# Dropout, matmul and layernorm kernel re-blocked from 21 blocks of 3×128 rows to 16 blocks of 4×126 rows, with a 128-row final tile and a padded output

A Trainium2 kernel in raw Bass, reviewed for correctness before it was run.

## The reference

~~~python
import numpy as np
import jax
import jax.numpy as jnp
def _softmax(x, axis=-1):
    return jax.nn.softmax(x, axis=axis)
def _gelu(x):
    return jax.nn.gelu(x, approximate=True)
def _silu(x):
    return jax.nn.silu(x)
def _sigmoid(x):
    return jax.nn.sigmoid(x)
def _layernorm(x, axis=-1, eps=1e-05):
    m = jnp.mean(x, axis=axis, keepdims=True)
    v = jnp.var(x, axis=axis, keepdims=True)
    return (x - m) / jnp.sqrt(v + eps)
def _scatter_add(tgt, idx, src, axis=0):
    return tgt.at[idx].add(src)
def _segment_sum(src, seg, n):
    return jax.ops.segment_sum(src, seg, n)
kernel_name = 'mk_adj_resnorm_d1_adj_r2_853fbe'
def setup_inputs(seed: int=0):
    np.random.seed(seed)
    _w = jnp.asarray
    def _rec_inputs():
        import jax
        import jax.numpy as jnp
        _gk = jax.random.key(seed)
        x = -0.000929 + 1 * jax.random.normal(jax.random.fold_in(_gk, 1), (8192, 64), jnp.float32)
        _a = jax.random.bernoulli(jax.random.fold_in(_gk, 2), 0.00195312, (8192, 8192))
        _a = jnp.logical_or(_a, jnp.swapaxes(_a, -1, -2))
        _a = jnp.logical_or(_a, jnp.eye(8192, dtype=bool))
        _af = _a.astype(jnp.float32)
        _af = _af * jax.random.uniform(jax.random.fold_in(_gk, 3), (8192, 8192), jnp.float32, 0.05, 1)
        adj = _af
        return (x, adj)
    x, adj = _rec_inputs()
    def _L0_gnn_setup():
        import jax, jax.numpy as jnp
        import numpy as np
        P_DROP = 0.1
        key = jax.random.key(seed)
        k1, k2, k3 = jax.random.split(key, 3)
        N, D = (8192, 64)
        x = jax.random.normal(k1, (N, D), dtype=jnp.float32)
        adj = jax.random.uniform(k2, (N, N), dtype=jnp.float32)
        u = jax.random.uniform(k3, (N, D), dtype=jnp.float32)
        return {'x': x, 'adj': adj, 'u': u}
    _L0_gnn_all = _L0_gnn_setup()
    _L0_gnn_in = {k: v for k, v in _L0_gnn_all.items() if k in ('u',)}
    del _L0_gnn_all
    return {'x': x, 'adj': adj, 'L0_gnn_u': _L0_gnn_in['u']}
def reference(x, adj, L0_gnn_u):
    import jax
    import jax.numpy as jnp
    def _L0_gnn_ref(x, adj, u):
        import jax, jax.numpy as jnp
        import numpy as np
        P_DROP = 0.1
        keep = (u >= P_DROP).astype(x.dtype)
        x_drop = x * keep / (1.0 - P_DROP)
        return jnp.matmul(adj, x_drop)
    x = _layernorm(x + _L0_gnn_ref(x, adj, L0_gnn_u), axis=-1)
    return x
_drawn_inputs = setup_inputs
def setup_inputs(seed=0):
    import zlib
    import numpy as np
    out = dict(_drawn_inputs(seed))
    spreads = {}
    factors = {}
    for name, (base, spread) in spreads.items():
        noise = np.random.default_rng([zlib.crc32(name.encode()), seed]).standard_normal(out[name].shape)
        drawn = base * np.exp(spread * noise) if base else spread * noise
        out[name] = jnp.asarray(drawn.astype(out[name].dtype))
    for name, factor in factors.items():
        out[name] = (out[name] * factor).astype(out[name].dtype)
    return out
~~~

## The kernel before

This version passed the check below.

~~~python
from contextlib import ExitStack
from concourse import bass, mybir
P = 128
N = 8192
D = 64
CHUNKS = N // P
TILES = 2
PAIRS = CHUNKS // TILES
DMA = 16
ROWS = P
GROUPS = 3
WIDTH = GROUPS * ROWS
BLOCKS = (CHUNKS - 1) // GROUPS
PAIR = TILES * WIDTH
SLOT_PAIRS = [(0, 11), (11, 22), (22, 32)]
SLOTS = len(SLOT_PAIRS)
SLOT = max(q1 - q0 for q0, q1 in SLOT_PAIRS) * PAIR
PARTS = [(0, 0, 6), (0, 6, 11), (1, 11, 17), (1, 17, 22), (2, 22, 26), (2, 26, 29), (2, 29, 31), (2, 31, 32)]
IN_SLOT = [sum(part[0] == s for part in PARTS) for s in range(SLOTS)]
FINAL = [(0, 8), (8, 16), (16, 22), (22, 26), (26, 29), (29, 31), (31, 32)]
P_DROP = 0.1
EPS = 1e-5
def dropout_matmul_layernorm(nc, x, u, adj, adj_final, out):
    fp32 = mybir.dt.float32
    ALU = mybir.AluOpType
    x_dram = x.rearrange("(p c) d -> p (c d)", p=P)
    u_dram = u.rearrange("(p c) d -> p (c d)", p=P)
    out_dram = out.rearrange("(p g) d -> p (g d)", p=P)
    with ExitStack() as ctx:
        def sbuf(name, shape):
            return ctx.enter_context(nc.sbuf_tensor(name, shape, fp32))
        def psum(name, shape):
            return ctx.enter_context(nc.psum_tensor(name, shape, fp32))
        def semaphore(name):
            return ctx.enter_context(nc.semaphore(name))
        x_sb = sbuf("x_sb", [P, CHUNKS, D])
        dropped = sbuf("dropped", [P, CHUNKS, D])
        raw = sbuf("raw", [P, SLOTS, SLOT])
        eye = sbuf("eye", [P, P])
        join = sbuf("join", [P, D])
        sums = sbuf("sums", [P, WIDTH])
        final_sums = sbuf("final_sums", [P, P])
        rows = sbuf("rows", [ROWS, GROUPS, D])
        stats = sbuf("stats", [ROWS, GROUPS, 6])
        moments = sbuf("moments", [ROWS, GROUPS, 2])
        var_eps = sbuf("var_eps", [ROWS, GROUPS])
        minus_half = sbuf("minus_half", [P, GROUPS])
        rstd = sbuf("rstd", [ROWS, GROUPS])
        normed = sbuf("normed", [ROWS, BLOCKS * GROUPS, D])
        final_stats = sbuf("final_stats", [P, 6])
        final_moments = sbuf("final_moments", [P, 2])
        final_var = sbuf("final_var", [P, 1])
        final_rstd = sbuf("final_rstd", [P, 1])
        final_normed = sbuf("final_normed", [P, D])
        acc = psum("acc", [P, 512])
        turned = psum("turned", [P, 512 // D, D])
        final_acc = psum("final_acc", [P, 512])
        final_turned = psum("final_turned", [P, 512])
        x_loaded = semaphore("x_loaded")
        u_loaded = semaphore("u_loaded")
        raw_loaded = [semaphore(f"raw_loaded{s}") for s in range(SLOTS)]
        part_loaded = [semaphore(f"part_loaded{n}") for n in range(len(PARTS))]
        final_loaded = [semaphore(f"final_loaded{n}") for n in range(len(FINAL))]
        landed = semaphore("landed")
        drop_scaled = semaphore("drop_scaled")
        x_dropped = semaphore("x_dropped")
        squares_zeroed = semaphore("squares_zeroed")
        join_half = semaphore("join_half")
        eye_ready = semaphore("eye_ready")
        join_ready = semaphore("join_ready")
        multiplied = semaphore("multiplied")
        final_multiplied = semaphore("final_multiplied")
        sums_ready = semaphore("sums_ready")
        final_sums_ready = semaphore("final_sums_ready")
        block_turned = semaphore("block_turned")
        final_turned_ready = semaphore("final_turned_ready")
        turned_free = semaphore("turned_free")
        stats_ready = semaphore("stats_ready")
        moments_ready = semaphore("moments_ready")
        minus_half_ready = semaphore("minus_half_ready")
        var_ready = semaphore("var_ready")
        rstd_ready = semaphore("rstd_ready")
        normed_ready = semaphore("normed_ready")
        blocks_stored = semaphore("blocks_stored")
        final_stored = semaphore("final_stored")
        block = ctx.enter_context(nc.Block())
        def store_blocks(engine, b0, b1):
            engine.dma_start(out_dram[:, b0 * GROUPS * D:b1 * GROUPS * D],
                             normed[:, b0 * GROUPS:b1 * GROUPS, :]).then_inc(blocks_stored, DMA)
        @block.sync
        def _(sp):
            def load_part(b, n):
                s, q0, q1 = PARTS[n]
                q_slot = SLOT_PAIRS[s][0]
                sp.dma_start(raw[:, s, (q0 - q_slot) * PAIR:(q1 - q_slot) * PAIR],
                             adj[b, :, q0 * PAIR:q1 * PAIR]).then_inc(part_loaded[n], DMA)
            def load_slot(b, s):
                q0, q1 = SLOT_PAIRS[s]
                sp.dma_start(raw[:, s, 0:(q1 - q0) * PAIR],
                             adj[b, :, q0 * PAIR:q1 * PAIR]).then_inc(raw_loaded[s], DMA)
            sp.dma_start(dropped[:, :, :], u_dram).then_inc(u_loaded, DMA)
            sp.dma_start(x_sb[:, :, :], x_dram).then_inc(x_loaded, DMA)
            for s in range(SLOTS):
                load_slot(0, s)
            with sp.Fori(1, BLOCKS - 2) as b:
                for s in range(SLOTS):
                    sp.wait_ge(multiplied, (b - 1) * SLOTS + s + 1)
                    load_slot(b, s)
            for s in range(SLOTS - 1):
                sp.wait_ge(multiplied, (BLOCKS - 3) * SLOTS + s + 1)
                load_slot(BLOCKS - 2, s)
            sp.wait_ge(multiplied, (BLOCKS - 2) * SLOTS)
            for n, (s, q0, q1) in enumerate(PARTS):
                if s == SLOTS - 1:
                    load_part(BLOCKS - 2, n)
            for n, (s, q0, q1) in enumerate(PARTS):
                if q0 == SLOT_PAIRS[s][0]:
                    sp.wait_ge(multiplied, (BLOCKS - 2) * SLOTS + s + 1)
                load_part(BLOCKS - 1, n)
            sp.wait_ge(multiplied, (BLOCKS - 1) * SLOTS + 1)
            pair = TILES * P
            for n, (q0, q1) in enumerate(FINAL):
                sp.dma_start(raw[:, 0, q0 * pair:q1 * pair],
                             adj_final[:, q0 * pair:q1 * pair]).then_inc(final_loaded[n], DMA)
            sp.wait_ge(normed_ready, BLOCKS - 1)
            store_blocks(sp, 0, BLOCKS - 1)
            sp.wait_ge(blocks_stored, 2 * DMA)
        @block.tensor
        def _(pe):
            def multiply(sum_bank, width, s, q_slot, q0, q1):
                for q in range(q0, q1):
                    for t in range(TILES):
                        start = ((q - q_slot) * TILES + t) * width
                        last = nc.tensor.matmul(sum_bank[t * D:(t + 1) * D, 0:width], dropped[:, t * PAIRS + q, :],
                                                raw[:, s, start:start + width],
                                                start=(q == 0), stop=(q == PAIRS - 1))
                return last
            pe.wait_ge(x_dropped, 1)
            pe.wait_ge(eye_ready, 1)
            pe.wait_ge(join_ready, 1)
            nc.tensor.matmul(final_turned[:, 0:D], eye[:, :], x_sb[:, CHUNKS - 1, :], start=True, stop=False)
            with pe.Fori(0, BLOCKS) as b:
                for n, (s, q0, q1) in enumerate(PARTS):
                    pe.wait_ge(landed, b * len(PARTS) + n + 1)
                    last = multiply(acc, WIDTH, s, SLOT_PAIRS[s][0], q0, q1)
                    if q1 == SLOT_PAIRS[s][1]:
                        last.then_inc(multiplied, 1)
                pe.wait_ge(sums_ready, b + 1)
                for i in range(GROUPS):
                    last = nc.tensor.matmul(turned[0:ROWS, i, :], sums[:, i * ROWS:(i + 1) * ROWS], join[:, :],
                                            start=True, stop=True)
                last.then_inc(block_turned, 1)
            for n, (q0, q1) in enumerate(FINAL):
                pe.wait_ge(final_loaded[n], DMA)
                last = multiply(final_acc, P, 0, 0, q0, q1)
            last.then_inc(final_multiplied, 1)
            pe.wait_ge(final_sums_ready, 1)
            nc.tensor.matmul(final_turned[:, 0:D], final_sums[:, :], join[:, :],
                             start=False, stop=True).then_inc(final_turned_ready, 1)
        @block.scalar
        def _(act):
            act.sem_inc(turned_free, 1)
            for b in range(BLOCKS):
                act.wait_ge(multiplied, b * SLOTS + SLOTS)
                act.wait_ge(turned_free, b + 1)
                nc.scalar.copy(sums[:, :], acc[:, 0:WIDTH]).then_inc(sums_ready, 1)
            act.wait_ge(normed_ready, BLOCKS)
            store_blocks(act, BLOCKS - 1, BLOCKS)
            act.wait_ge(final_multiplied, 1)
            nc.scalar.copy(final_sums[:, :], final_acc[:, 0:P]).then_inc(final_sums_ready, 1)
            act.wait_ge(normed_ready, BLOCKS + 1)
            act.dma_start(out_dram[:, (CHUNKS - 1) * D:CHUNKS * D], final_normed[:, :]).then_inc(final_stored, DMA)
            act.wait_ge(final_stored, DMA)
        @block.vector
        def _(dve):
            dve.wait_ge(u_loaded, DMA)
            nc.vector.tensor_scalar(dropped[:, :, :], dropped[:, :, :], P_DROP, 1.0 / (1.0 - P_DROP),
                                    ALU.is_ge, ALU.mult).then_inc(drop_scaled, 1)
            dve.wait_ge(drop_scaled, 1)
            dve.wait_ge(x_loaded, DMA)
            nc.vector.tensor_tensor(dropped[:, :, :], dropped[:, :, :], x_sb[:, :, :],
                                    ALU.mult).then_inc(x_dropped, 1)
            with dve.Fori(0, BLOCKS) as b:
                dve.wait_ge(block_turned, b + 1)
                nc.vector.tensor_tensor(rows[:, :, :], turned[0:ROWS, 0:GROUPS, :],
                                        x_sb[0:ROWS, bass.ds(b * GROUPS, GROUPS), :], ALU.add).then_inc(turned_free, 1)
                dve.wait_ge(turned_free, b + 2)
                for i in range(GROUPS):
                    last = nc.vector.bn_stats(stats[:, i, :], rows[:, i, :])
                last.then_inc(stats_ready, 1)
                dve.wait_ge(stats_ready, b + 1)
                dve.nop(nofuse=True)
                for i in range(GROUPS):
                    last = nc.vector.bn_aggr(moments[:, i, :], stats[:, i, :])
                last.then_inc(moments_ready, 1)
                dve.wait_ge(moments_ready, b + 1)
                nc.vector.tensor_scalar(var_eps[:, :], moments[:, :, 1], EPS, None, ALU.add).then_inc(var_ready, 1)
                dve.wait_ge(rstd_ready, b + 1)
                for i in range(GROUPS):
                    last = nc.vector.tensor_scalar(normed[:, bass.ds(b * GROUPS + i, 1), :], rows[:, i, :],
                                                   moments[:, i, 0:1], rstd[:, i:i + 1], ALU.subtract, ALU.mult)
                last.then_inc(normed_ready, 1)
                dve.wait_ge(normed_ready, b + 1)
            dve.wait_ge(final_turned_ready, 1)
            nc.vector.bn_stats(final_stats[:, :], final_turned[:, 0:D]).then_inc(stats_ready, 1)
            dve.wait_ge(stats_ready, BLOCKS + 1)
            nc.vector.bn_aggr(final_moments[:, :], final_stats[:, :]).then_inc(moments_ready, 1)
            dve.wait_ge(moments_ready, BLOCKS + 1)
            nc.vector.tensor_scalar(final_var[:, :], final_moments[:, 1:2], EPS, None, ALU.add).then_inc(var_ready, 1)
            dve.wait_ge(rstd_ready, BLOCKS + 1)
            nc.vector.tensor_scalar(final_normed[:, :], final_turned[:, 0:D], final_moments[:, 0:1],
                                    final_rstd[:, 0:1], ALU.subtract, ALU.mult).then_inc(normed_ready, 1)
        @block.gpsimd
        def _(pool):
            def rsqrt(b):
                pool.wait_ge(var_ready, b + 1)
                nc.gpsimd.tensor_tensor(rstd[:, :], var_eps[:, :], minus_half[0:ROWS, :],
                                        ALU.pow).then_inc(rstd_ready, 1)
            def pass_slot(b, s):
                pool.wait_ge(raw_loaded[s], b * DMA + DMA)
                pool.sem_inc(landed, IN_SLOT[s])
            def pass_part(n, loads):
                pool.wait_ge(part_loaded[n], loads * DMA)
                pool.sem_inc(landed, 1)
            nc.gpsimd.memset(minus_half[:, :], -0.5).then_inc(minus_half_ready, 1)
            nc.gpsimd.memset(eye[:, :], 0.0).then_inc(squares_zeroed, 1)
            nc.gpsimd.memset(join[:, :], 0.0).then_inc(squares_zeroed, 1)
            pool.wait_ge(squares_zeroed, 2)
            nc.gpsimd.affine_select(out=eye[:, :], in_=eye[:, :], compare_op=ALU.not_equal, fill=1.0,
                                    base=0, pattern=[[-1, P]], channel_multiplier=1).then_inc(eye_ready, 1)
            nc.gpsimd.affine_select(out=join[:, :], in_=join[:, :], compare_op=ALU.not_equal, fill=1.0,
                                    base=0, pattern=[[-1, D]], channel_multiplier=1).then_inc(join_half, 1)
            pool.wait_ge(join_half, 1)
            nc.gpsimd.affine_select(out=join[:, :], in_=join[:, :], compare_op=ALU.not_equal, fill=1.0,
                                    base=-D, pattern=[[-1, D]], channel_multiplier=1).then_inc(join_ready, 1)
            pool.wait_ge(minus_half_ready, 1)
            pass_slot(0, 0)
            with pool.Fori(0, BLOCKS - 2) as b:
                for s in range(1, SLOTS):
                    pass_slot(b, s)
                pass_slot(b + 1, 0)
                rsqrt(b)
            for s in range(1, SLOTS - 1):
                pass_slot(BLOCKS - 2, s)
            for n, (s, q0, q1) in enumerate(PARTS):
                if s == SLOTS - 1:
                    pass_part(n, 1)
            for n, (s, q0, q1) in enumerate(PARTS):
                pass_part(n, 2 if s == SLOTS - 1 else 1)
                if n == 1:
                    rsqrt(BLOCKS - 2)
            rsqrt(BLOCKS - 1)
            pool.wait_ge(var_ready, BLOCKS + 1)
            nc.gpsimd.tensor_tensor(final_rstd[:, :], final_var[:, :], minus_half[:, 0:1],
                                    ALU.pow).then_inc(rstd_ready, 1)
def kernel(x, adj, L0_gnn_u):
    import numpy as np
    import concourse.bacc as bacc
    from concourse.bass_utils import run_bass_kernel_spmd
    groups = np.asarray(adj).reshape(P, CHUNKS, P, TILES, PAIRS)
    full = groups[:, :CHUNKS - 1].reshape(P, BLOCKS, GROUPS, P, TILES, PAIRS).transpose(1, 3, 5, 4, 2, 0)
    final = groups[:, CHUNKS - 1].transpose(1, 3, 2, 0)
    arrays = {
        "x_dram": np.ascontiguousarray(x),
        "u_dram": np.ascontiguousarray(L0_gnn_u),
        "adj_dram": np.ascontiguousarray(full).reshape(BLOCKS, P, PAIRS * PAIR),
        "adj_final_dram": np.ascontiguousarray(final).reshape(P, CHUNKS * P),
    }
    nc = bacc.Bacc("TRN2", target_bir_lowering=False, num_devices=1)
    fp32 = mybir.dt.float32
    args = [nc.dram_tensor(name, a.shape, fp32, kind="ExternalInput").ap() for name, a in arrays.items()]
    out = nc.dram_tensor("out_dram", (N, D), fp32, kind="ExternalOutput").ap()
    dropout_matmul_layernorm(nc, *args, out)
    got = run_bass_kernel_spmd(nc, [arrays], core_ids=[0])
    return got.results[0]["out_dram"]
~~~

## The change

The change widens each matmul's moving operand from 384 to 504 columns, so 16 blocks of four 126-row groups cover the first 8064 output rows and one 128-row tile covers the rest. The last rows of `x` ride along as a 65th chunk of `x_sb`, and their results go to 128 extra rows of the output, which the host joins with the first 8064. `normed` becomes a full 128-partition tile, zeroed from partition 96 up, so the block stores still span all partitions. The final tile's last pair of matmuls now accumulates straight into `final_turned`, which shortens the tail after the last load.

~~~diff
--- before.py
+++ after.py
@@ -6,12 +6,12 @@
 CHUNKS = N // P
 TILES = 2
 PAIRS = CHUNKS // TILES
 DMA = 16
-ROWS = P
-GROUPS = 3
+ROWS = 126
+GROUPS = 4
 WIDTH = GROUPS * ROWS
-BLOCKS = (CHUNKS - 1) // GROUPS
+BLOCKS = CHUNKS // GROUPS
 PAIR = TILES * WIDTH
 SLOT_PAIRS = [(0, 11), (11, 22), (22, 32)]
 SLOTS = len(SLOT_PAIRS)
 SLOT = max(q1 - q0 for q0, q1 in SLOT_PAIRS) * PAIR
@@ -22,19 +22,18 @@
 EPS = 1e-5
 def dropout_matmul_layernorm(nc, x, u, adj, adj_final, out):
     fp32 = mybir.dt.float32
     ALU = mybir.AluOpType
-    x_dram = x.rearrange("(p c) d -> p (c d)", p=P)
     u_dram = u.rearrange("(p c) d -> p (c d)", p=P)
-    out_dram = out.rearrange("(p g) d -> p (g d)", p=P)
+    out_dram = out[0:N, :].rearrange("(p g) d -> p (g d)", p=P)
     with ExitStack() as ctx:
         def sbuf(name, shape):
             return ctx.enter_context(nc.sbuf_tensor(name, shape, fp32))
         def psum(name, shape):
             return ctx.enter_context(nc.psum_tensor(name, shape, fp32))
         def semaphore(name):
             return ctx.enter_context(nc.semaphore(name))
-        x_sb = sbuf("x_sb", [P, CHUNKS, D])
+        x_sb = sbuf("x_sb", [P, CHUNKS + 1, D])
         dropped = sbuf("dropped", [P, CHUNKS, D])
         raw = sbuf("raw", [P, SLOTS, SLOT])
         eye = sbuf("eye", [P, P])
         join = sbuf("join", [P, D])
@@ -45,9 +44,9 @@
         moments = sbuf("moments", [ROWS, GROUPS, 2])
         var_eps = sbuf("var_eps", [ROWS, GROUPS])
         minus_half = sbuf("minus_half", [P, GROUPS])
         rstd = sbuf("rstd", [ROWS, GROUPS])
-        normed = sbuf("normed", [ROWS, BLOCKS * GROUPS, D])
+        normed = sbuf("normed", [P, CHUNKS, D])
         final_stats = sbuf("final_stats", [P, 6])
         final_moments = sbuf("final_moments", [P, 2])
         final_var = sbuf("final_var", [P, 1])
         final_rstd = sbuf("final_rstd", [P, 1])
@@ -63,8 +62,9 @@
         final_loaded = [semaphore(f"final_loaded{n}") for n in range(len(FINAL))]
         landed = semaphore("landed")
         drop_scaled = semaphore("drop_scaled")
         x_dropped = semaphore("x_dropped")
+        normed_zeroed = semaphore("normed_zeroed")
         squares_zeroed = semaphore("squares_zeroed")
         join_half = semaphore("join_half")
         eye_ready = semaphore("eye_ready")
         join_ready = semaphore("join_ready")
@@ -74,8 +74,9 @@
         final_sums_ready = semaphore("final_sums_ready")
         block_turned = semaphore("block_turned")
         final_turned_ready = semaphore("final_turned_ready")
         turned_free = semaphore("turned_free")
+        rows_ready = semaphore("rows_ready")
         stats_ready = semaphore("stats_ready")
         moments_ready = semaphore("moments_ready")
         minus_half_ready = semaphore("minus_half_ready")
         var_ready = semaphore("var_ready")
@@ -98,9 +99,9 @@
                 q0, q1 = SLOT_PAIRS[s]
                 sp.dma_start(raw[:, s, 0:(q1 - q0) * PAIR],
                              adj[b, :, q0 * PAIR:q1 * PAIR]).then_inc(raw_loaded[s], DMA)
             sp.dma_start(dropped[:, :, :], u_dram).then_inc(u_loaded, DMA)
-            sp.dma_start(x_sb[:, :, :], x_dram).then_inc(x_loaded, DMA)
+            sp.dma_start(x_sb[:, :, :], x).then_inc(x_loaded, DMA)
             for s in range(SLOTS):
                 load_slot(0, s)
             with sp.Fori(1, BLOCKS - 2) as b:
                 for s in range(SLOTS):
@@ -126,35 +127,42 @@
             store_blocks(sp, 0, BLOCKS - 1)
             sp.wait_ge(blocks_stored, 2 * DMA)
         @block.tensor
         def _(pe):
-            def multiply(sum_bank, width, s, q_slot, q0, q1):
+            def multiply(sum_bank, width, s, q_slot, q0, q1, pairs):
                 for q in range(q0, q1):
                     for t in range(TILES):
                         start = ((q - q_slot) * TILES + t) * width
                         last = nc.tensor.matmul(sum_bank[t * D:(t + 1) * D, 0:width], dropped[:, t * PAIRS + q, :],
                                                 raw[:, s, start:start + width],
-                                                start=(q == 0), stop=(q == PAIRS - 1))
+                                                start=(q == 0), stop=(q == pairs - 1))
                 return last
             pe.wait_ge(x_dropped, 1)
+            pe.wait_ge(x_loaded, DMA)
             pe.wait_ge(eye_ready, 1)
             pe.wait_ge(join_ready, 1)
-            nc.tensor.matmul(final_turned[:, 0:D], eye[:, :], x_sb[:, CHUNKS - 1, :], start=True, stop=False)
+            nc.tensor.matmul(final_turned[:, 0:D], eye[:, :], x_sb[:, CHUNKS, :], start=True, stop=False)
             with pe.Fori(0, BLOCKS) as b:
                 for n, (s, q0, q1) in enumerate(PARTS):
                     pe.wait_ge(landed, b * len(PARTS) + n + 1)
-                    last = multiply(acc, WIDTH, s, SLOT_PAIRS[s][0], q0, q1)
+                    last = multiply(acc, WIDTH, s, SLOT_PAIRS[s][0], q0, q1, PAIRS)
                     if q1 == SLOT_PAIRS[s][1]:
                         last.then_inc(multiplied, 1)
                 pe.wait_ge(sums_ready, b + 1)
                 for i in range(GROUPS):
                     last = nc.tensor.matmul(turned[0:ROWS, i, :], sums[:, i * ROWS:(i + 1) * ROWS], join[:, :],
                                             start=True, stop=True)
                 last.then_inc(block_turned, 1)
+            q_last = PAIRS - 1
             for n, (q0, q1) in enumerate(FINAL):
                 pe.wait_ge(final_loaded[n], DMA)
-                last = multiply(final_acc, P, 0, 0, q0, q1)
+                if q0 < q_last:
+                    last = multiply(final_acc, P, 0, 0, q0, q1, q_last)
             last.then_inc(final_multiplied, 1)
+            for t in range(TILES):
+                start = (q_last * TILES + t) * P
+                nc.tensor.matmul(final_turned[:, 0:D], raw[:, 0, start:start + P], dropped[:, t * PAIRS + q_last, :],
+                                 start=False, stop=False)
             pe.wait_ge(final_sums_ready, 1)
             nc.tensor.matmul(final_turned[:, 0:D], final_sums[:, :], join[:, :],
                              start=False, stop=True).then_inc(final_turned_ready, 1)
         @block.scalar
@@ -168,19 +176,20 @@
             store_blocks(act, BLOCKS - 1, BLOCKS)
             act.wait_ge(final_multiplied, 1)
             nc.scalar.copy(final_sums[:, :], final_acc[:, 0:P]).then_inc(final_sums_ready, 1)
             act.wait_ge(normed_ready, BLOCKS + 1)
-            act.dma_start(out_dram[:, (CHUNKS - 1) * D:CHUNKS * D], final_normed[:, :]).then_inc(final_stored, DMA)
+            act.dma_start(out[N:N + P, :], final_normed[:, :]).then_inc(final_stored, DMA)
             act.wait_ge(final_stored, DMA)
         @block.vector
         def _(dve):
             dve.wait_ge(u_loaded, DMA)
             nc.vector.tensor_scalar(dropped[:, :, :], dropped[:, :, :], P_DROP, 1.0 / (1.0 - P_DROP),
                                     ALU.is_ge, ALU.mult).then_inc(drop_scaled, 1)
             dve.wait_ge(drop_scaled, 1)
             dve.wait_ge(x_loaded, DMA)
-            nc.vector.tensor_tensor(dropped[:, :, :], dropped[:, :, :], x_sb[:, :, :],
+            nc.vector.tensor_tensor(dropped[:, :, :], dropped[:, :, :], x_sb[:, 0:CHUNKS, :],
                                     ALU.mult).then_inc(x_dropped, 1)
+            dve.wait_ge(normed_zeroed, 1)
             with dve.Fori(0, BLOCKS) as b:
                 dve.wait_ge(block_turned, b + 1)
                 nc.vector.tensor_tensor(rows[:, :, :], turned[0:ROWS, 0:GROUPS, :],
                                         x_sb[0:ROWS, bass.ds(b * GROUPS, GROUPS), :], ALU.add).then_inc(turned_free, 1)
@@ -232,8 +241,9 @@
                                     base=0, pattern=[[-1, D]], channel_multiplier=1).then_inc(join_half, 1)
             pool.wait_ge(join_half, 1)
             nc.gpsimd.affine_select(out=join[:, :], in_=join[:, :], compare_op=ALU.not_equal, fill=1.0,
                                     base=-D, pattern=[[-1, D]], channel_multiplier=1).then_inc(join_ready, 1)
+            nc.gpsimd.memset(normed[96:P, :, :], 0.0).then_inc(normed_zeroed, 1)
             pool.wait_ge(minus_half_ready, 1)
             pass_slot(0, 0)
             with pool.Fori(0, BLOCKS - 2) as b:
                 for s in range(1, SLOTS):
@@ -256,20 +266,23 @@
 def kernel(x, adj, L0_gnn_u):
     import numpy as np
     import concourse.bacc as bacc
     from concourse.bass_utils import run_bass_kernel_spmd
-    groups = np.asarray(adj).reshape(P, CHUNKS, P, TILES, PAIRS)
-    full = groups[:, :CHUNKS - 1].reshape(P, BLOCKS, GROUPS, P, TILES, PAIRS).transpose(1, 3, 5, 4, 2, 0)
-    final = groups[:, CHUNKS - 1].transpose(1, 3, 2, 0)
+    adj = np.asarray(adj)
+    split = ROWS * CHUNKS
+    full = adj[:split].reshape(ROWS, BLOCKS, GROUPS, P, TILES, PAIRS).transpose(1, 3, 5, 4, 2, 0)
+    final = adj[split:].reshape(P, P, TILES, PAIRS).transpose(1, 3, 2, 0)
+    x = np.asarray(x)
     arrays = {
-        "x_dram": np.ascontiguousarray(x),
+        "x_dram": np.concatenate([x.reshape(P, CHUNKS * D), x[split:]], axis=1),
         "u_dram": np.ascontiguousarray(L0_gnn_u),
         "adj_dram": np.ascontiguousarray(full).reshape(BLOCKS, P, PAIRS * PAIR),
         "adj_final_dram": np.ascontiguousarray(final).reshape(P, CHUNKS * P),
     }
     nc = bacc.Bacc("TRN2", target_bir_lowering=False, num_devices=1)
     fp32 = mybir.dt.float32
     args = [nc.dram_tensor(name, a.shape, fp32, kind="ExternalInput").ap() for name, a in arrays.items()]
-    out = nc.dram_tensor("out_dram", (N, D), fp32, kind="ExternalOutput").ap()
+    out = nc.dram_tensor("out_dram", (N + P, D), fp32, kind="ExternalOutput").ap()
     dropout_matmul_layernorm(nc, *args, out)
     got = run_bass_kernel_spmd(nc, [arrays], core_ids=[0])
-    return got.results[0]["out_dram"]
+    rows = got.results[0]["out_dram"]
+    return np.concatenate([rows[:split], rows[N:]])
~~~

## The check

The check is the build for the chip, then a run in the instruction-level simulator with its race detector on. The run must end, and the outputs must be finite and agree with the reference within bounds. The ways it can end:

A. it passes
B. a data race: two accesses to the same memory (SBUF, PSUM or DRAM) that nothing orders, a PSUM bank conflict among them
C. a semaphore race: a wait that different increments can meet, or an increment or clear that is not ordered with a wait and can change what the wait sees
D. deadlock or hang: instructions wait on each other for ever, whether the build finds the cycle, the simulator stops, or the run times out
E. NaN or inf turns up in an output or on the way
F. wrong values: finite, but they differ from the reference by more than the check allows
G. a read of memory that was never written or still holds another tile's data, or an access out of bounds
H. the build refuses the kernel: no space, an operand or instruction that the hardware rules do not allow, or a check of the builder such as low-precision accumulation
I. the chip stops the program with an error

## The review, before the run

**Operand shapes after ROWS became 126.** Before the change every `[:, ...]` slice in the vector loop meant 128 partitions. Now `rows`, `stats`, `moments`, `var_eps` and `rstd` have 126, while `normed = sbuf("normed", [P, CHUNKS, D])` has 128.

- The add is consistent: `rows[:, :, :]`, `turned[0:ROWS, 0:GROUPS, :]` and `x_sb[0:ROWS, ...]` are all [126, 4, 64].
- `bn_stats`, `bn_aggr`, `var_eps` and the Pool `pow` (`minus_half[0:ROWS, :]`) are all 126.
- The normalising write was not adapted: `nc.vector.tensor_scalar(normed[:, bass.ds(b * GROUPS + i, 1), :], rows[:, i, :], moments[:, i, 0:1], rstd[:, i:i + 1], ...)`. Its output is [128, 1, 64], or 8192 elements. Its input is [126, 64], or 8064 elements, and both pointer scalars are [126, 1].

The old code shows that a rank difference is accepted ([128, 1, 64] against [128, 64]). There the partition and element counts matched, and now neither does. The Trainium skill's page "SBUF — State Buffer" says an instruction carries a single active-channel count, so no encoding has 128 output and 126 input partitions. The line needed `normed[0:ROWS, ...]`. The memset of `normed[96:P, :, :]` shows that partitions 126 and 127 were meant to stay zero.

If no shape check caught this, a 128-channel execution would read `rows[126:128]`, which nothing writes. This line deserves the least trust. The declared but unused `rows_ready` also suggests that edits to this loop are incomplete.

**normed ordering.** The Pool memset increments `normed_zeroed`, DVE waits for it before the loop, and SP stores after `normed_ready` reaches 15. That is ordered. Start partition 96 with 32 partitions is legal.

**Space.** `raw` is 3 × 11088 × 4 = 133056 bytes per partition. All tensors together take about 187 kB, below the roughly 208 KiB usable. PSUM uses four one-bank tensors, and 504 fp32 columns fit one bank.

**Counts with BLOCKS = 16.**
- SP loads blocks 0 to 13 whole. Block 14 comes as two slots plus parts, and block 15 as parts.
- Pool passes match: 15 loads on `raw_loaded[0]` and `raw_loaded[1]`, 14 on `raw_loaded[2]`, and two on each slot-2 part.
- `landed` advances by 8 per block.
- `multiplied` reaches 48. The final load waits for 46, which is block 15's slot 0.
- `turned_free` starts with ACT's single increment. The `b + 1` and `b + 2` waits are as before.

**Buffers reused.**
- `acc` is rewritten only after `sums_ready` reaches `b + 1`.
- `turned` is rewritten only after ACT's `turned_free` wait.
- The final tile needs 8192 columns of the 11088 in `raw` slot 0.

**Final tile.**
- `multiply` covers q = 0 to 30 and stops at `pairs - 1 = 30`.
- The last FINAL part is waited for but skipped, so `last` is still the q = 30 matmul when it receives `final_multiplied`.
- The two direct matmuls use `raw[:, 0, start:start + P]` as the stationary operand, with start = 7936 and 8064. They give [row, d] and match the layout (p, q, t, r).
- The group in `final_turned` opens with `start=True` before the loop. No other group uses that bank.

**Layouts.**
- Row r·64 + b·4 + g matches `reshape(ROWS, BLOCKS, GROUPS, ...)` and `x_sb[0:ROWS, bass.ds(b * GROUPS, GROUPS), :]`.
- `x_sb[:, CHUNKS, :]` holds row 8064 + p.
- `rows[:split]` followed by `rows[N:]` gives 8192 rows in order.

**Numerics.** Everything is fp32, and only the final tile's summation order changed.

Chances: A 9%, B 2%, C 1%, D 1%, E 4%, F 2%, G 7%, H 73%, I 1%.
Forecast: H

## The result

The version was refused by the build.

~~~text
AssertionError: tensor_scalar partition size mismatch: AP[0] has 128 partitions, AP[1] has 126 partitions
  line 285, in kernel: dropout_matmul_layernorm(nc, *args, out)
  line 182, in dropout_matmul_layernorm: @block.vector
  line 209, in _: last = nc.vector.tensor_scalar(normed[:, bass.ds(b * GROUPS + i, 1), :], rows[:, i, :],
~~~

## The repair

A later version passed the same check. Against the failing version:

~~~diff
--- before.py
+++ after.py
@@ -181,6 +181,7 @@
             act.wait_ge(final_stored, DMA)
         @block.vector
         def _(dve):
+            nc.vector.memset(normed[96:P, :, :], 0.0).then_inc(normed_zeroed, 1)
             dve.wait_ge(u_loaded, DMA)
             nc.vector.tensor_scalar(dropped[:, :, :], dropped[:, :, :], P_DROP, 1.0 / (1.0 - P_DROP),
                                     ALU.is_ge, ALU.mult).then_inc(drop_scaled, 1)
@@ -206,7 +207,7 @@
                 nc.vector.tensor_scalar(var_eps[:, :], moments[:, :, 1], EPS, None, ALU.add).then_inc(var_ready, 1)
                 dve.wait_ge(rstd_ready, b + 1)
                 for i in range(GROUPS):
-                    last = nc.vector.tensor_scalar(normed[:, bass.ds(b * GROUPS + i, 1), :], rows[:, i, :],
+                    last = nc.vector.tensor_scalar(normed[0:ROWS, bass.ds(b * GROUPS + i, 1), :], rows[:, i, :],
                                                    moments[:, i, 0:1], rstd[:, i:i + 1], ALU.subtract, ALU.mult)
                 last.then_inc(normed_ready, 1)
                 dve.wait_ge(normed_ready, b + 1)
@@ -242,7 +243,6 @@
             pool.wait_ge(join_half, 1)
             nc.gpsimd.affine_select(out=join[:, :], in_=join[:, :], compare_op=ALU.not_equal, fill=1.0,
                                     base=-D, pattern=[[-1, D]], channel_multiplier=1).then_inc(join_ready, 1)
-            nc.gpsimd.memset(normed[96:P, :, :], 0.0).then_inc(normed_zeroed, 1)
             pool.wait_ge(minus_half_ready, 1)
             pass_slot(0, 0)
             with pool.Fori(0, BLOCKS - 2) as b:
~~~

## Which parts matter

Each of these was run through the same check:

- only the part of the repair at lines 184 to 184 (from `dve.wait_ge(u_loaded, DMA)`) of the failing version: was refused by the build, as before
- only the part of the repair at lines 209 to 209 (from `last = nc.vector.tensor_scalar(normed[:, bass.ds(b * GROUPS + i, 1), :`) of the failing version: failed with a data race ("RaceCondition: Serialization hazard (Pool instruction with Q7 core 6 writing SBUF partitions 96-111 then Pool instruction with Q7 core 0 writing SBUF partitions 96-111): the earlier instruction is Pool instruction #11 and engine Pool is only synchronized with Pool instructions through #10 when the current instruction issues; two Q7 cores both reading, or both writing, the same 16 SBUF partitions at the same time can corrupt data and hang the Pool engine (seen on trn2 hardware). Make the Pool engine wait for the earlier instruction's completion before it ")
- only the part of the repair at lines 245 to 245 (from `nc.gpsimd.memset(normed[96:P, :, :], 0.0).then_inc(normed_zeroed, 1)`) of the failing version: was refused by the build, as before
- the repair without its part at lines 184 to 184 (from `dve.wait_ge(u_loaded, DMA)`) of the failing version: deadlocked ("DeadlockException: Deadlock detected! / simulate(): machine quiescent with 41 timeline(s) still parked — deadlock: /   core 0 I-168: parked on DeviceAcquire { device: Engine { engine: PE, component: WAIT_STAGE }, role: OTHER, parts: DeviceParts { mask: 65535, mode: 0 } }")
- the repair without its part at lines 209 to 209 (from `last = nc.vector.tensor_scalar(normed[:, bass.ds(b * GROUPS + i, 1), :`) of the failing version: was refused by the build, as before
- the repair without its part at lines 245 to 245 (from `nc.gpsimd.memset(normed[96:P, :, :], 0.0).then_inc(normed_zeroed, 1)`) of the failing version: failed with a data race ("RaceCondition: Serialization hazard (Pool instruction with Q7 core 6 writing SBUF partitions 96-111 then Pool instruction with Q7 core 0 writing SBUF partitions 96-111): the earlier instruction is Pool instruction #11 and engine Pool is only synchronized with Pool instructions through #10 when the current instruction issues; two Q7 cores both reading, or both writing, the same 16 SBUF partitions at the same time can corrupt data and hang the Pool engine (seen on trn2 hardware). Make the Pool engine wait for the earlier instruction's completion before it ")

## Why

The build stops at the normalising write in the vector loop:

`last = nc.vector.tensor_scalar(normed[:, bass.ds(b * GROUPS + i, 1), :], rows[:, i, :],`

The change sets `ROWS = 126`. `rows`, `moments` and `rstd` are declared with `ROWS` and shrink to 126 partitions. `normed` goes the other way, from `[ROWS, BLOCKS * GROUPS, D]` to `[P, CHUNKS, D]`, which keeps it at 128. Before the change `ROWS` was `P`, so `normed[:, ...]` and `rows[:, i, :]` agreed. Now the output has 128 partitions and the input 126. The message reports exactly those numbers: AP[0] is the output and AP[1] is `rows[:, i, :]`. Every value of `i` has the same mismatch.

Writing `normed[0:ROWS, ...]` at line 209 removes this refusal. It is a cure: output, input and both pointer scalars then cover the same 126 partitions. Partitions 126 and 127 keep the zeros that the memset puts there. The runs agree, because every variant without this edit is refused as before.

The edit does not suffice. With line 209 alone the kernel builds and then fails with a data race inside the Pool engine. Q7 core 6 writes partitions 96-111 in one Pool instruction, and core 0 writes the same partitions in a later one. The message gives the earlier one only as Pool instruction #11 and the later one no number. The code points to the last `affine_select` on `join` followed by `nc.gpsimd.memset(normed[96:P, :, :], 0.0)`:

- `join` spans all 128 partitions, so core 6 falls on 96-111.
- The memset is the only Pool instruction that starts at partition 96, which fits core 0 working on 96-111.
- Between the two there is no wait. `pool.wait_ge(join_half, 1)` reaches no further than the `affine_select` before, which fits the message's "only synchronized with Pool instructions through #10".

The tensors differ; the hazard is over partitions, not bytes.

The other two parts of the repair move the memset to the vector engine. The new `nc.vector.memset(normed[96:P, :, :], 0.0)` increments `normed_zeroed`, and DVE's own `dve.wait_ge(normed_zeroed, 1)` still orders it before the loop that overwrites partitions 96 to 125. Keeping the Pool memset beside the new one leaves the same race. Deleting it without the new one deadlocks.

In that deadlock `normed_zeroed` has no increment left, so DVE stops before its loop. By the code, Pool then stops in `rsqrt(0)`, whose wait on `var_ready` needs DVE's loop, after it has passed block 0 and slot 0 of block 1, so `landed` stays at 10. PE multiplies that slot and then waits for `landed` to reach 11, while ACT waits for `multiplied` to reach 6 and it stays at 4. The printed message shows a parked PE instruction but not this whole chain.

Within this repair all three parts are therefore needed: line 209 for the refusal, and the added and removed memsets together for the race behind it. No line of the repair is idle.

The race message also suggests a Pool wait for the earlier instruction. A `pool.wait_ge(join_ready, 1)` before the original memset, together with the edit at line 209, would be the smaller change. It was not run.

## On a chip

The mismatched instruction never reaches a chip, and the Trainium skill's page "SBUF — State Buffer" gives an instruction one active-channel count, so 128 and 126 partitions cannot both be encoded. The Pool hazard behind it would matter: the tool message says such overlap can corrupt data and hang the Pool engine, and that it was seen on trn2 hardware. The skill's page "GPSIMD Engine Reference" agrees that consecutive Pool instructions do not synchronise the cores, though it ties each core to fixed partitions, while the message puts core 0 on 96-111.

## The review in hindsight

The forecast was right. The deciding step was listing each operand of the vector loop with its partition count after `ROWS` became 126, which left `normed[:, ...]` as the one that disagreed. The review also gave the correct edit, `normed[0:ROWS, ...]`.

It missed the second fault. "That is ordered. Start partition 96 with 32 partitions is legal." traced the memset only against its consumers, DVE and SP. It did not look at the Pool instruction just before it. The last `affine_select` on `join` increments `join_ready`, and Pool never waits for that before issuing a memset with a different start partition. With line 209 alone corrected, that is where the check failed, so 9% for A against 2% for B was the wrong order for a build that accepted the line.

The edits to the loop were indeed incomplete, but the unused `rows_ready` was not itself a fault: the repair leaves that semaphore unused and passes.

## What to carry to other kernels

When a constant that used to equal the partition count changes, list every instruction whose operands mix tensors sized by it with tensors sized by `P`, and check that a bare `[:]` still gives the same partition count on all of them. After finding a build refusal, keep reading, because a second fault may stand behind it, as the run with line 209 alone showed. When a new GpSimd instruction starts at a partition other than 0, check that a Pool wait or an explicit drain stands between it and any Pool instruction before or after it in which a different Q7 core also reads, or also writes, the same 16 partitions, even in other tensors. When an instruction that increments a semaphore is deleted, check that each waiter still gets its increment from the work it must follow, or no longer needs the wait.
